# A change to a kernel

A Trainium2 kernel in Tile. Each change is traced through the code before it is run; then its result is given, and at the end why.

## The inputs

The reference program's inputs, by name, type and shape:

~~~text
x: float32 [4096, 256]
adj: float32 [4096, 4096]
L0_gnn_W: float32 [256, 256]
L0_gnn_a: float32 [128, 4]
L0_gnn_bias: float32 [1, 256]
L0_gnn_res_w: float32 [256, 256]
L0_gnn_res_b: float32 [256]
L1_gnn_W1: float32 [64, 256]
L1_gnn_W2: float32 [64, 64]
L1_gnn_W3: float32 [64, 256]
L1_gnn_U1: float32 [2, 256, 256]
L1_gnn_U2: float32 [2, 256, 256]
L1_gnn_ln_g: float32 [256]
L1_gnn_ln_b: float32 [256]
~~~

## The kernel

This version passes the check below. Parts that the changes do not touch are left out, as marked.

~~~python
from contextlib import ExitStack
import concourse.bass as bass
import concourse.tile as tile
from concourse import mybir
from concourse.masks import make_identity
from concourse._compat import with_exitstack
F32 = mybir.dt.float32
I32 = mybir.dt.int32
I16 = mybir.dt.int16
U8 = mybir.dt.uint8
BF16 = mybir.dt.bfloat16
F16 = mybir.dt.float16
# ... lines 13 to 16 left out
AX = mybir.AxisListType
PSUM = bass.MemoryType.PSUM
DRAM = bass.MemoryType.DRAM
P = 128
# ... lines 21 to 23 left out
DA = 64
STEPS = 2
# ... lines 26 to 33 left out
def rsqrt_of(nc, pool, var, eps, name):
    std = pool.tile(list(var.shape), F32, tag="std", name=f"std{name}")
    nc.scalar.activation(std, var, AF.Sqrt, bias=eps)
    def rest():
        r = pool.tile(list(var.shape), F32, tag="rstd", name=f"rstd{name}")
# ... lines 39 to 41 left out
def rsqrt_by_exp(nc, eng, pool, var, eps, name):
    def tiny(tag):
        return pool.tile(list(var.shape), F32, tag=tag, name=f"{tag}{name}")
# ... lines 45 to 63 left out
def tile_graph_layers(
    ctx: ExitStack,
    tc: tile.TileContext,
    x: bass.AP,
    xT: bass.AP,
    adjT: bass.AP,
    W: bass.AP,
    a: bass.AP,
    bias: bass.AP,
    res_w: bass.AP,
    res_b: bass.AP,
    W1T: bass.AP,
    W2T: bass.AP,
    W3T: bass.AP,
    U1T: bass.AP,
    U2T: bass.AP,
    ln_g: bass.AP,
    ln_b: bass.AP,
    out: bass.AP,
):
    nc = tc.nc
    N = x.shape[0]
    NT = N // P
    assert N <= 4096 and N % 1024 == 0
    nc.scalar.preload_act_table_set("natural_log_exp_and_others")
    const = ctx.enter_context(tc.tile_pool(name="const", bufs=1))
    dram = ctx.enter_context(tc.tile_pool(name="dram", bufs=1, space=DRAM))
# ... lines 91 to 94 left out
    feats = ctx.enter_context(tc.tile_pool(name="feats", bufs=1))
    def room(name, dtype=F32):
        return feats.tile([P, NT, D + 2], dtype, tag="xf", name=name)
    xf = room("xf")[:, :, : D + 1]
# ... lines 99 to 101 left out
    def keys(name, dtype=F32R):
        return const.tile([P, N], dtype, tag="kT", name=name)
    landing, kT = keys("landing", F32), []
    def load_weights():
        nc.sync.dma_start(w1, W1T.rearrange("(c p) a -> p c a", p=P))
        for k in range(2):
            nc.sync.dma_start(w2[:, k, :], W2T)
            nc.sync.dma_start(w3[:, :, k, :], W3T.rearrange("(c p) a -> p c a", p=P))
    x1_d = dram.tile([N, D], F32, name="x1_d")
# ... lines 111 to 117 stand in the diff
    adj32_d = dram.tile([N, N], F32, name="adj32_d")
    high_d = dram.tile([STEPS, N, D], F16, name="high_d")
    low_d = dram.tile([STEPS, N, D], F32, name="low_d")
    narrow = const.tile([P, 1], F32, name="narrow")
    graph_attention(
        tc, x, xT, adjT, W, a, bias, res_w, res_b, ident, eps, w3, landing,
        lambda: kT.append(keys("kT")) or kT[0], xf, x1_d, src_d, mask_d, adj_d, narrow, load_weights,
    )
# ... lines 126 to 132 stand in the diff
        xf = room("xf_again")[:, :, : D + 1]
        landing = keys("landing_again", F32)
        graph_attention(
            tc, x, xT, adjT, W, a, bias, res_w, res_b, ident, eps, w3, landing, None, xf, x1_d, src_d,
            mask_d, adj_d, None, None,
        )
        nucleus_general(
            tc, adjT, w1, w2, w3, landing, U1T, U2T, ln_g, ln_b, ident, eps, xf, x1_d, xf1_d, out
# ... lines 141 to 144 left out
def graph_attention(
    ctx, tc, x, xT, adjT, W, a, bias, res_w, res_b, ident, eps, w3, landing, keys, xf, x1_d, src_d,
    mask_d, adj_d, narrow, load_more,
):
    nc = tc.nc
    N = x.shape[0]
    NT = N // P
    NB = N // 512
    HN = N // 2
    HT = HN // P
    HB = HN // 512
    E_BUFS = 4
    MASK_BUFS = 9
    by_factors = narrow is not None
    one = ctx.enter_context(tc.tile_pool(name="g_one", bufs=1))
    two = ctx.enter_context(tc.tile_pool(name="g_two", bufs=2))
    ps_acc = ctx.enter_context(tc.tile_pool(name="g_acc", bufs=1, space=PSUM))
    ps = ctx.enter_context(tc.tile_pool(name="g_ps", bufs=5, space=PSUM))
    def shorten(b):
        rows, cols = slice(b * 512, (b + 1) * 512), slice(HN, N)
        nc.gpsimd.dma_start(adj_d[rows, cols], adjT[rows, cols])
    turn = one.tile([P, 1], U8, name="turn")
    nc.gpsimd.memset(xf[:, :, D : D + 1], 1.0)
# ... lines 168 to 182 left out
    for h in range(H):
        rows = slice((h % 2) * F, (h % 2 + 1) * F)
# ... lines 185 to 189 left out
    more = two.tile([P, 4, F], F32, tag="part", name="more").rearrange("p q f -> p (q f)")
    nc.sync.dma_start(added, bias.to_broadcast([P, D]))
    nc.sync.dma_start(more, res_b.to_broadcast([P, D]))
# ... lines 193 to 207 left out
    for c in range(2):
        cols = slice(c * P, (c + 1) * P)
# ... lines 210 to 215 left out
    top = one.tile([P, 1], F32, name="top")
# ... lines 217 to 223 left out
    def sources(half):
# ... lines 225 to 281 left out
        ext = two.tile([P, 4 * H], F32, tag="part", name="ext")
# ... lines 283 to 285 left out
        ext_all = two.tile([P, 4 * H], F32, tag="part", name="ext_all")
# ... lines 287 to 304 left out
    class Flat:
        def __init__(self):
            self.js = [j for j in range(NT) if j % 16 not in WITH_FLAT]
# ... lines 308 to 347 left out
    kept = []
    class Keys:
        def __init__(self, b):
            self.b = b
# ... lines 352 to 362 left out
        def copy(self):
# ... lines 364 to 368 left out
        def product(self):
# ... lines 370 to 386 left out
    class Head:
        def __init__(self, half, h):
            self.half, self.h, self.id = half, h, f"{half}_{h}"
            self.cols = slice(half * HN, (half + 1) * HN)
            self.t0 = half * HT
            self.oT, self.op, self.rest = {}, {}, {}
# ... lines 393 to 420 left out
        def add(self, b):
            part = self.op[b // 2][:, :, (b % 2) * F : (b % 2 + 1) * F]
            t = two.tile([P, 4, F], F32, tag="part", name=f"part{self.id}_{b}")
# ... lines 424 to 426 left out
            tiles = slice(self.t0 + b * 4, self.t0 + (b + 1) * 4)
# ... lines 428 to 433 left out
    class Piece:
        def __init__(self, head, j):
            self.head, self.j, self.id = head, j, f"{head.id}_{j}"
            self.rows = slice(j * P, (j + 1) * P)
            self.less = by_factors and j % 16 not in WITH_FLAT
# ... lines 439 to 441 left out
                self.adj = two.tile([P, HN], F32, tag="adj", name=f"adj{self.id}", bufs=3)
# ... lines 443 to 476 left out
                self.other = two.tile([P, HN], F32, tag="adj", name=f"other{self.id}", bufs=3)
# ... lines 478 to 503 left out
        def product(self):
# ... lines 505 to 510 left out
            parts = [
# ... lines 512 to 524 left out
    plan = []
    def at(time, part, *args):
        plan.append((time, len(plan), part, args))
    def carry_out():
        for _, _, part, args in sorted(plan, key=lambda e: e[:2]):
            part(*args)
        plan.clear()
    time = 0
# ... lines 533 to 535 left out
    at(-19.5, sources, 0)
    for t in range(NT):
# ... lines 538 to 540 left out
        late = 1.7 if by_factors else 0.02
        at(when + late, project_evict, t)
        at(when + late + 0.001, residual_evict, t)
    at(NT - 8 if by_factors else -17, sources, 1)
    at(NT + 20 if by_factors else -16, bounds)
    for head in heads:
        at(max(time - 12, -6), head.load)
        for j in range(NT):
# ... lines 549 to 561 left out
            at(time + 0.6, piece.product)
# ... lines 563 to 572 left out
        for b in range(HB):
            at(time + 4.9 + b, head.add, b)
            if head.h == H - 1:
# ... lines 576 to 578 left out
                if keys is None:
                    continue
                parts = Keys(head.half * HB + b)
                at(time + 8.5 + k, parts.transpose)
                at(time + 9.7 + k, parts.copy)
                at(time + 10.6 + k, parts.product)
                at(time + 11.8 + k, parts.evict)
                at(time + 12.3 + k, parts.evict_rest)
# ... lines 587 to 589 left out
    ):
        carry_out()
CHUNK = 128
TOP = 8
# ... lines 594 to 598 left out
ROUNDS = (3, 6)
SHARES = (4.0, 2.0)
START, SLOPE = 0.2, -2.65
ALONE = (0.04, 0.025)
SCALE = 2.0**11
TOL = 1e-5
FEW = 8
EASY = 28
HARD = 5
ROOM = HARD * P
# ... lines 609 to 615 stand in the diff
    NT = N // P
    NB = N // 512
    NC = N // CHUNK
    JC = 4
    one = ctx.enter_context(tc.tile_pool(name="f_one", bufs=1))
    two = ctx.enter_context(tc.tile_pool(name="f_two", bufs=2))
    big = ctx.enter_context(tc.tile_pool(name="f_big", bufs=3))
    tiny = ctx.enter_context(tc.tile_pool(name="f_tiny", bufs=3))
    ps = ctx.enter_context(tc.tile_pool(name="f_tr", bufs=5, space=PSUM))
    ps_one = ctx.enter_context(tc.tile_pool(name="f_ps", bufs=1, space=PSUM))
    us = []
    for k, u in enumerate((U1T, U2T)):
# ... lines 628 to 630 left out
        us.append(t)
    gb = one.tile([P, 2, D], F32, name="gb")
    nc.sync.dma_start(gb[:, 0, :], ln_g.to_broadcast([P, D]))
    nc.sync.dma_start(gb[:, 1, :], ln_b.to_broadcast([P, D]))
# ... lines 635 to 641 left out
    small = filled("small", 1e-6)
    ones = filled("ones", 1.0)
    def row(name, values):
        t = one.tile([P, len(values)], F32, name=name)
        for k, v in enumerate(values):
            nc.gpsimd.memset(t[:, k : k + 1], v)
        return t
    gains = [
        row(f"gains{n}", [down for _, down, _ in e] + [e[-1][2]]) for n, e in enumerate(EST)
    ]
    aims = [
        row(f"aims{n}", [aim for aim, _, _ in e] + list(SHARES) * n) for n, e in enumerate(EST)
    ]
    xa = one.tile([P, NT, D + 1], F32, name="xa")
    nc.gpsimd.memset(xa[:, :, D : D + 1], 1.0)
# ... lines 657 to 666 left out
    OWN = NT - EASY
    FIRST = OWN + HARD
# ... lines 669 to 675 left out
    def spare(length):
        nonlocal free
        part = w[:, free : free + length]
        free += length
        return part
    diags = [spare(FEW * P).rearrange("p (k c) -> p k c", k=FEW) for _ in range(2)]
    hx = spare(HARD * D).rearrange("p (b d) -> p b d", d=D)
    before = spare(P)
    every = spare(P)
    gathered = [
        p3[:, k * FEW * D : (k + 1) * FEW * D].rearrange("p (k d) -> p k d", d=D) for k in range(2)
    ]
    nc.gpsimd.memset(every, 1.0)
    nc.gpsimd.affine_select(
        before, every, pattern=[[1, P]], compare_op=ALU.is_gt, fill=0.0, base=0, channel_multiplier=-1
    )
    sums_before = [one.tile([P, FEW + 1], F32, name=f"sums_before{k}") for k in range(2)]
    for t in sums_before:
# ... lines 694 to 707 stand in the diff
    fits = one.tile([P, 1], F32, name="fits")
    def transposed(src, name):
        tp = ps.tile([P, 512], F32, tag="tr", name=f"tp_{name}")
        for c in range(2):
            nc.tensor.transpose(tp[:, c * P : (c + 1) * P], src[:, c * P : (c + 1) * P], ident)
        def copy():
            t = two.tile([P, 2, P], F32, tag="xt", name=f"t_{name}", bufs=3)
            nc.scalar.copy(t.rearrange("p c i -> p (c i)"), tp[:, : 2 * P])
            return t
        return copy
    class Parts:
        def __init__(self, n, i, src):
            self.n, self.i, self.src = n, i, src
        def first(self):
            name = f"{self.n}_{self.i}"
# ... lines 723 to 726 left out
        def second(self):
            nc.gpsimd.tensor_tensor(self.scaled, self.scaled, self.high, ALU.subtract)
            rows = slice(self.i * P, (self.i + 1) * P)
            nc.sync.dma_start(high_d[self.n, rows], self.high)
            nc.sync.dma_start(low_d[self.n, rows], self.scaled)
    def lengthen(i):
        rows = slice(i * P, (i + 1) * P)
        nc.scalar.dma_start(adj32_d[rows], adjT[rows])
    def load_parts(n):
        if n == 0:
            low.append(room("low", F32R))
# ... lines 738 to 740 left out
        for b in range(NB):
            rows, ts = slice(b * 512, (b + 1) * 512), slice(b * 4, (b + 1) * 4)
            for part, dram in ((high, high_d), (words, low_d)):
                nc.sync.dma_start(
                    part[:, ts, :D], dram[n, rows].rearrange("(q p) d -> p q d", p=P)
                )
    def keys(b):
        xt = []
        for c in range(2):
            tp = ps.tile([P, 512], F32, tag="tr", name=f"tpk{b}_{c}")
            for q in range(4):
                nc.tensor.transpose(
                    tp[:, q * P : (q + 1) * P], xa[:, b * 4 + q, c * P : (c + 1) * P], ident
                )
            t = two.tile([P, 512], F32, tag="at", name=f"xkt{b}_{c}", bufs=3)
            if c:
                nc.scalar.copy(t, tp)
            else:
                nc.vector.tensor_copy(t, tp)
            xt.append(t)
# ... lines 761 to 765 left out
        part = kT[:, b * 512 : (b + 1) * 512]
        nc.scalar.copy(part, kp)
        nc.vector.tensor_tensor(part[DA:], kp[DA:, :], part[DA:], ALU.subtract)
    class RowTile:
        def __init__(self, n, i, hard=None):
            self.n, self.i, self.hard = n, i, hard
            self.id = f"{n}_{i}" if hard is None else f"{n}_h{hard}"
            self.cur = xa if n else xf
            self.at = FIRST + i if n else i - EASY if hard is None else OWN + hard
            self.own = hx[:, hard, :] if hard is not None else self.cur[:, i, :]
            self.est = EST[n]
        def tiny(self, tag, cols=1, bufs=None):
            return tiny.tile([P, cols], F32, tag=tag, name=f"{tag}{self.id}", bufs=bufs)
        def front_transpose(self):
            self.xt_copy = transposed(self.own, f"x{self.id}")
# ... lines 781 to 783 left out
            qp = ps_one.tile([P, 512], F32, tag="misc", name=f"qp{self.id}")
# ... lines 785 to 789 left out
        def front_q1_copy(self):
            qp = self.qp1
            self.q1 = two.tile([DA, P], F32, tag="q1", name=f"q1_{self.id}", bufs=1)
            nc.scalar.copy(self.q1, qp[:DA, :P])
        def front_q(self):
            qp = ps_one.tile([P, 512], F32, tag="misc", name=f"qq{self.id}")
# ... lines 796 to 819 left out
        def tops(self, src, b):
# ... lines 821 to 825 left out
        def top(self):
# ... lines 827 to 832 left out
        def spread(self, k):
            cols = slice(k * N // 2, (k + 1) * N // 2)
# ... lines 835 to 842 left out
        def exp(self, k):
            cols = slice(k * N // 2, (k + 1) * N // 2)
# ... lines 845 to 851 left out
        def exp_cand(self):
# ... lines 853 to 899 left out
        def estimate_half(self):
            cols = self.p[:, N // 2 :]
# ... lines 902 to 934 left out
        def move(self, k):
            last = k == len(self.est) - 1
# ... lines 937 to 972 left out
        def lift(self):
# ... lines 974 to 978 left out
        def final(self):
# ... lines 980 to 982 left out
        def sort(self, k):
# ... lines 984 to 990 left out
            best = self.s[:, k * TOP : (k + 1) * TOP]
# ... lines 992 to 995 left out
        def edge(self):
# ... lines 997 to 1034 left out
        def select(self):
# ... lines 1036 to 1038 left out
        def cut(self, k):
            for c in range(k * NC // 4, (k + 1) * NC // 4):
                cols = slice(c * CHUNK, (c + 1) * CHUNK)
# ... lines 1042 to 1044 left out
            cols = slice(k * N // 4, (k + 1) * N // 4)
# ... lines 1046 to 1059 left out
            at = two.tile([P, 512], F32, tag="at", name=f"at{self.id}_{b}", bufs=3)
# ... lines 1061 to 1065 left out
        def product(self, b):
# ... lines 1067 to 1079 left out
            self.ax = two.tile([P, D + 1], F32, tag="rows", name=f"ax{self.id}", bufs=3)
# ... lines 1081 to 1101 left out
    class EasyTile(RowTile):
        def __init__(self, i):
            self.n, self.i, self.id = 0, i, f"e{i}"
            self.own, self.hard = xf[:, i, :], None
            self.k = i % 2
        def logits(self, b):
# ... lines 1108 to 1110 left out
            lp = self.lps[b] = ps.tile([P, 512], F32, tag="tr", name=f"lp{self.id}_{b}")
# ... lines 1112 to 1115 left out
        def best(self):
# ... lines 1117 to 1121 left out
        def find(self):
            self.ti = tiny.tile([P, FEW], mybir.dt.uint32, tag="ti", name=f"ti{self.id}")
            nc.vector.max_index(self.ti, self.tv, self.p)
        def mass_half(self, k):
            cols = slice(k * N // 2, (k + 1) * N // 2)
            nc.scalar.activation(
                junk_s, self.p[:, cols], AF.Exp, bias=self.ntop, accum_out=self.sums[:, k : k + 1]
            )
        def exps(self):
            self.pe = self.tiny("pe", FEW)
            nc.scalar.activation(self.pe, self.tv, AF.Exp, bias=self.ntop)
        def weights(self):
            sb = sums_before[self.k]
            nc.vector.tensor_tensor_scan(
                sb[:, 1:], self.pe, minus.to_broadcast([P, FEW]), 0.0, ALU.add, ALU.max
# ... lines 1137 to 1143 left out
            nc.vector.scalar_tensor_tensor(
                wt, sb[:, :FEW], goal, self.pe, ALU.is_lt, ALU.mult, accum_out=mass
            )
            nc.vector.tensor_scalar(
                is_hard[:, self.i : self.i + 1], sb[:, FEW:], goal, None, ALU.is_lt
# ... lines 1149 to 1152 left out
            nc.vector.tensor_tensor(
                self.diag,
                ident.rearrange("p (o c) -> p o c", o=1).to_broadcast([P, FEW, P]),
                wt.rearrange("p (k o) -> p k o", o=1).to_broadcast([P, FEW, P]),
                ALU.mult,
            )
        def gather(self, k):
            nc.gpsimd.indirect_dma_start(
                gathered[self.k][:, k, :],
                None,
                x1_d,
                bass.IndirectOffsetOnAxis(ap=self.ti[:, k : k + 1].bitcast(I32), axis=0),
            )
        def add(self):
            self.ap = ps_one.tile([P, 512], F32, tag="ap", name=f"ap{self.id}")
            for k in range(FEW):
                nc.tensor.matmul(
                    self.ap[:, :D],
                    self.diag[:, k, :],
                    gathered[self.k][:, k, :],
                    start=k == 0,
                    stop=k == FEW - 1,
                )
        def store(self):
            rows = two.tile([P, D + 1], F32, tag="rows", name=f"ax{self.id}", bufs=3)[:, :D]
# ... lines 1178 to 1215 stand in the diff
        )
    def load_xa(b):
        nc.sync.dma_start(
            xa[:, b * 4 : (b + 1) * 4, :D],
            xa1_d[b * 512 : (b + 1) * 512, :].rearrange("(q p) d -> p q d", p=P),
        )
    class Mix:
        def __init__(self, n, i):
            self.n, self.i, self.id = n, i, f"{n}_{i}"
            self.adj, self.in_parts = {}, True
        def load(self, jc):
            cols = slice(self.i * P, (self.i + 1) * P)
            def rows_of(src, dtype, length, tag, bufs):
                js = slice(jc * JC * P, (jc * JC + length) * P)
                t = two.tile(
                    [P, length, P], dtype, tag=tag, name=f"{tag}{self.id}_{jc}", bufs=bufs
                )
                nc.sync.dma_start(
                    t.bitcast(F32) if dtype == F32R else t,
                    src[js, cols].rearrange("(j p) i -> p j i", p=P),
# ... lines 1236 to 1244 left out
        def times(self, adj, j, start=False, stop=False):
            if self.in_parts:
                parts = [low[0][:, j, :], high[:, j, :]]
            else:
                parts = [xf[:, j, :]]
            for k, (a, part) in enumerate(zip(adj, parts)):
                nc.tensor.matmul(
# ... lines 1252 to 1255 left out
                    stop=stop and k == len(parts) - 1,
                )
        def mix(self, jc):
            if jc == 0:
                self.rp = ps_one.tile([P, 512], F32, tag="rp", name=f"rp{self.id}")
# ... lines 1261 to 1264 left out
        def evict(self):
            self.times([ident_r, ident8] if self.in_parts else [ident], self.i, stop=True)
            self.fx = two.tile([P, D + 1], F32, tag="rows", name=f"fx{self.id}", bufs=3)
            nc.scalar.copy(self.fx, self.rp[:, : D + 1])
        def done(self):
# ... lines 1270 to 1273 left out
            if self.n < STEPS - 1:
                nc.sync.dma_start(xf1_d[self.i * P : (self.i + 1) * P, :], rows)
                self.parts = Parts(1, self.i, rows)
                self.parts.first()
        def done_parts(self):
            if self.n < STEPS - 1:
                self.parts.second()
        def out_load(self):
            rows = slice(self.i * P, (self.i + 1) * P)
            self.xa2 = two.tile([P, D], F32, tag="xa2", name=f"xa2b{self.id}", bufs=1)
            nc.sync.dma_start(self.xa2, xa2_d[rows, :])
        def out_load_f(self):
            rows = slice(self.i * P, (self.i + 1) * P)
            self.xa2 = None
            self.xf1 = two.tile([P, D], F32, tag="xf1", name=f"xf1b{self.id}", bufs=1)
            nc.sync.dma_start(self.xf1, xf1_d[rows, :])
        def out_load_x(self):
            rows = slice(self.i * P, (self.i + 1) * P)
            self.res = two.tile([P, D], F32, tag="res", name=f"res{self.id}", bufs=2)
            nc.sync.dma_start(self.res, x1_d[rows, :])
        def out_transpose(self, k):
            src = xa[:, self.i, :D] if k == 2 else (self.xf1, self.fx[:, :D], None, self.xa2)[k]
# ... lines 1296 to 1298 left out
        def out_product(self, k):
            if k == 0:
                self.zp = ps_one.tile([P, 512], F32, tag="misc", name=f"zp{self.id}")
# ... lines 1302 to 1329 left out
            h = self.h
            nc.gpsimd.tensor_tensor(h, h, gb[:, 0, :], ALU.mult)
            nc.gpsimd.tensor_tensor(self.res, self.res, gb[:, 1, :], ALU.add)
            nc.gpsimd.tensor_tensor(h, h, self.res, ALU.add)
        def out_stats(self):
            self.stats("b")
        def out_store(self):
            self.scale()
            nc.sync.dma_start(out[self.i * P : (self.i + 1) * P, :], self.h)
    plan = []
    done = set()
    def each(name, *ks):
        return [(name, k) for k in ks]
    NEEDS = (
        dict(
            tops=lambda k: [("logits_evict", k[1])],
            top=lambda k: each("tops", *range(8)),
            exp=lambda k: each("tops", *range(8)) + each("spread", *k),
            exp_cand=lambda k: ["top"],
            scalars=lambda k: each("spread", 0, 1) + each("exp", 0, 1),
            scalars2=lambda k: ["scalars", "exp_cand"],
            estimate=lambda k: ["scalars2"] if k[0] == 0 else each("move", k[0] - 1),
            final=lambda k: ["lift"],
            sort=lambda k: ["final"] if k[0] == 0 else each("sort", k[0] - 1),
            edge=lambda k: each("sort", ROUNDS[0] - 1),
            select=lambda k: ["edge"],
            product_transpose=lambda k: ["select"],
        ),
        dict(
            top=lambda k: each("logits_evict", *range(8)),
            exp=lambda k: each("spread", *k),
            scalars=lambda k: each("spread", 0, 1) + each("exp", 0, 1),
            scalars2=lambda k: ["scalars"],
            estimate=lambda k: ["scalars2"] if k[0] == 0 else each("move", k[0] - 1),
            final=lambda k: ["lift"],
            tops=lambda k: ["final"],
            sort=lambda k: each("tops", *range(8)) if k[0] == 0 else each("sort", k[0] - 1),
            edge=lambda k: each("sort", ROUNDS[1] - 1),
            inside=lambda k: ["edge"],
            cut=lambda k: ["inside"],
            product_transpose=lambda k: each("cut", *range(4)),
        ),
    )
    BOTH = dict(
        logits=lambda k: ["front_q_rest"],
        spread=lambda k: ["top"],
        product_evict=lambda k: each("product", *range(8)),
        product_out=lambda k: ["product_evict"],
        best=lambda k: each("logits_evict", *range(8)),
        find=lambda k: ["best"],
        mass_half=lambda k: ["best"],
        exps=lambda k: ["best"],
        weights=lambda k: ["exps"] + each("mass_half", 0, 1),
        gather=lambda k: ["find"],
        add=lambda k: each("gather", *range(FEW)) + ["weights"],
        store=lambda k: ["add"],
        mix=lambda k: each("load", *k),
        evict=lambda k: each("mix", *range(8)),
        done=lambda k: ["evict"],
        out_transpose=lambda k: (["out_load_f"], ["done"], [], ["out_load"])[k[0]],
        out_sum=lambda k: each("out_product", 3) + ["out_load_x"],
# ... lines 1391 to 1394 left out
    def at(time, part, *args, does=None, needs=()):
        owner, name = getattr(part, "__self__", None), part.__name__
        mine = getattr(owner, "id", None)
        def key(entry):
            entry, k = (entry, ()) if isinstance(entry, str) else (entry[0], (entry[1],))
            return type(owner), mine, entry, k
        table = {**BOTH, **(NEEDS[owner.n] if isinstance(owner, RowTile) else {})}
        needs = list(needs)
        if owner is not None and name in table:
            needs += [key(entry) for entry in table[name](args)]
        own = (type(owner), mine, name, args[-1:] if name == "tops" else args)
        plan.append((time, len(plan), part, args, (does, own), needs))
    T1 = dict(tops=0.105, top=0.882, spread0=1.098, exp_cand=1.51, spread1=0.981, exp0=1.142, exp1=1.326, scalars=1.492, scalars2=1.591, est0=1.605, move0=1.71, est1=1.754, move1=1.853, lift=1.861, final=1.9, sort=1.985, edge=2.222, select=2.303, product=2.482, lag=0.234, out=0.381, qt=0.283, q1=0.498, q2=0.612, q3=0.68, space=0.114, apart=0.25, split=0.524, copy=0.037, block=0.001, late=0.001, qlate=0.004)
    T2 = dict(top=0.474, spread0=0.655, spread1=0.568, exp0=0.655, exp1=0.583, scalars=0.750, scalars2=0.774, est0=0.798, join0=0.810, move0=0.832, join1=0.945, move1=1.091, est2=1.179, join2=1.232, move2=1.461, lift=1.520, final=1.648, tops=1.651, sort=1.843, edge=1.977, inside=2.135, cut=2.221, product=2.354, lag=0.090, out=0.060, qt=-0.048, q1=0.440, q2=0.457, q3=0.528, space=0.067, apart=0.074, mix=0.576, copy=0.045, late=0.001, qlate=0.001, olate=0.001, block=0.001, gap=0.072)
    def carry_out():
        for _, _, part, args, does, needs in sorted(plan, key=lambda e: e[:2]):
            for need in needs:
                assert need in done, (does, need)
            part(*args)
            done.update(does)
        plan.clear()
    def place_product(t, time, T):
        space = T["space"]
        for k in range(8):
            at(time + k * space, t.product_transpose, k)
            at(time + k * space + T["late"], t.product_copy, k)
            at(min(time + k * space + T["lag"], time + 8 * space - 0.001), t.product, k)
        at(time + 8 * space + 0.001, t.product_evict)
        at(time + 8 * space + T["out"], t.product_out, does=("rows", t.id))
    def place_queries(t, time, T):
        at(time + T["qt"], t.front_transpose, needs=[("own", t.id)] if t.hard is not None else ())
        at(time + T["qt"] + T["qlate"], t.front_copy)
        at(time + T["q1"], t.front_q1)
        at(time + T["q1"] + T["qlate"], t.front_q1_copy)
        at(time + T["q2"], t.front_q)
        at(time + T["q2"] + T["qlate"], t.front_q_copy)
        at(time + T["q3"], t.front_q_rest)
    def place_mix(m, time, length):
        for jc in range(8):
            at(time + (jc - 3.5) * length / 8, m.load, jc)
            at(time + jc * (length - T2["gap"]) / 8 + T2["gap"], m.mix, jc, needs=[("parts", m.n)] if m.in_parts else ())
        at(time + length - 0.02, m.evict, does=("mixed", m.n, m.i))
        at(time + length + 0.12, m.done)
        at(time + length + 0.24, m.done_parts, does=("part", m.n + 1, m.i))
    def place_first(t, time):
        place_queries(t, time - 1, T1)
        for k in range(8):
            when = time + k // 2 * T1["apart"] + k % 2 * T1["block"]
            at(when + 0.01, t.logits, k, needs=[("eadd", i) for i in range(EASY if t.turn % 4 == 3 else 0)])
            at(when + T1["copy"], t.logits_evict, k)
            at(time + k // 2 * T1["apart"] + T1["tops"], t.tops, None, k)
        at(time + T1["top"], t.top)
        at(time + T1["spread0"], t.spread, 0)
        at(time + T1["exp_cand"], t.exp_cand)
        at(time + T1["spread1"], t.spread, 1)
        at(time + T1["exp0"], t.exp, 0)
        at(time + T1["exp1"], t.exp, 1)
        at(time + T1["scalars"], t.scalars)
        at(time + T1["scalars2"], t.scalars2)
        for k in range(len(EST[0])):
            at(time + T1[f"est{k}"], t.estimate, k)
            at(time + T1[f"est{k}"], t.join, k)
            at(time + T1[f"move{k}"], t.move, k)
        at(time + T1["lift"], t.lift, needs=[(RowTile, t.id, "move", (len(EST[0]) - 1,))])
        at(time + T1["final"], t.final, needs=[("w", t.before)] if t.before else ())
        for k in range(ROUNDS[0]):
            at(time + T1["sort"], t.sort, k, does=("w", t.id) if k == 0 else None)
        at(time + T1["edge"], t.edge)
        at(time + T1["select"], t.select)
        place_product(t, time + T1["product"], T1)
    def place_parts(i, time):
        parts = Parts(0, i, xf[:, i, :D])
# ... lines 1467 to 1473 stand in the diff
        for k in range(8):
            at(time + k * T["space"] + 0.005, t.logits, k)
            at(time + k * T["space"] + T["copy"], t.logits_evict, k)
        at(time + T["best"], t.best)
        at(time + T["find"], t.find)
        at(time + T["mass0"], t.mass_half, 0)
        at(time + T["mass1"], t.mass_half, 1)
        at(time + T["exps"], t.exps)
        free = [("eadd", t.i - 2)] if t.i > 1 else ()
        at(time + T["weights"], t.weights, does=("flags", t.i), needs=free)
        for k in range(FEW):
# ... lines 1485 to 1496 stand in the diff
            when = time + k // 2 * T2["apart"] + k % 2 * T2["block"]
            at(when + 0.01, t.logits, k)
            at(when + T2["copy"], t.logits_evict, k)
        at(time + T2["top"], t.top)
        for k in range(2):
            at(time + T2[f"spread{k}"], t.spread, k)
            at(time + T2[f"exp{k}"], t.exp, k)
        at(time + T2["scalars"], t.scalars)
        at(time + T2["scalars2"], t.scalars2)
        for k in range(len(EST[1])):
            if k:
                at(time + T2[f"move{k - 1}"] + 0.002, t.estimate_half, does=("est", t.id, k) if k == 1 else None)
            if k != 1:
                at(time + T2[f"est{k}"], t.estimate, k, does=("est", t.id, k))
            at(time + T2[f"join{k}"], t.join, k, does=("join", t.id, k), needs=[("est", t.id, k)])
            at(time + T2[f"move{k}"], t.move, k, needs=[("join", t.id, k)])
        at(time + T2["lift"], t.lift, needs=[("join", t.id, len(EST[1]) - 1), (RowTile, t.id, "move", (len(EST[1]) - 1,))])
        at(time + T2["final"], t.final, needs=[("w", f"1_{t.i - 1}")] if t.i else ())
        for b in range(8):
            at(time + T2["tops"], t.tops, w, b)
        for k in range(ROUNDS[1]):
            at(time + T2["sort"] + 0.018 * k, t.sort, k)
        at(time + T2["edge"], t.edge)
        at(time + T2["inside"], t.inside)
        for k in range(4):
            at(time + T2["cut"] + 0.04 * k, t.cut, k, does=("w", t.id) if k == 3 else None)
        place_product(t, time + T2["product"], T2)
    def place_out(m, time):
        at(time + 0.03, m.out_load, needs=[("rows", f"1_{m.i}")])
# ... lines 1526 to 1532 left out
        at(time + 0.54, m.out_norm)
        at(time + 0.74, m.out_stats)
        at(time + 0.92, m.out_store)
    mixes = [[Mix(n, i) for i in range(NT)] for n in range(STEPS)]
    first = list(mixes[0])
    engines = mybir.EngineType
    with tc.manual_schedule(
        engines={engines.PE, engines.Activation, engines.DVE, engines.Pool}
    ):
# ... lines 1542 to 1550 stand in the diff
        dense += [RowTile(0, i) for i in range(EASY + 3, NT)]
# ... lines 1552 to 1562 stand in the diff
        for b in range(EASY // 4):
            at(end + 3 + TE["xa"] + b * TE["xa_each"], load_xa, b, does=("xa", b), needs=[("rows", f"0_h{k}") for k in range(HARD)] + [("rows", f"e{i}") for i in range(4 * b, 4 * b + 4)])
        for k in range(3):
            first[0].in_parts = False
            place_mix(first.pop(0), TE["mix"] + TE["stretch"] * k, TE["stretch"])
        for s in (end, end + 1, end + 2):
            first[0].in_parts = False
            place_mix(first.pop(0), s + TE["tail"], 1)
        carry_out()
        for b in range(NB):
            at(-2 + b / NB, keys, b, needs=[("xa", b) if 4 * b < EASY else ("rows", f"0_{NT - 1}")])
        first[0].in_parts = False
        place_mix(first.pop(0), -2, 1)
        at(-0.8, load_parts, 0, does=("parts", 0), needs=[(kind, i) if kind == "long" else (kind, 0, i) for i in range(NT) for kind in ("part", "long")] + [("rows", t.id) for t in dense])
        for i in range(NT):
            place_second(RowTile(1, i), i)
        time = 0.0
        while first:
            place_mix(first.pop(0), time, T2["mix"])
            time += T2["mix"]
        at(time + 0.45, load_parts, 1, does=("parts", 1), needs=[("part", 1, i) for i in range(NT)] + [("mixed", 0, i) for i in range(NT)])
        time += 0.5
        free = 0.0
        for i, m in enumerate(mixes[1]):
            time = max(time, i + 3.4)
            place_mix(m, time, T2["mix"])
            time += T2["mix"]
# ... lines 1590 to 1592 left out
        carry_out()
# ... lines 1594 to 1597 left out
    nc.vector.tensor_tensor(all_m, all_m, all_e, ALU.subtract)
# ... lines 1599 to 1605 left out
    nc.vector.tensor_tensor(hard_ok, hard_ok, unused, ALU.max)
    nc.vector.tensor_copy(checks[:, SEARCHED:], fits)
    nc.vector.tensor_reduce(count, checks, AX.X, ALU.add)
    nc.vector.tensor_tensor(count, count, narrow, ALU.mult)
    cp = ps_one.tile([P, 512], F32, tag="misc", name="cp")
    nc.tensor.matmul(cp[:1, :1], count, ones, start=True, stop=True)
    nc.vector.tensor_scalar(
        flag[0:1, :], cp[:1, :1], -1.0, float((SEARCHED + 1) * P), ALU.mult, ALU.add
    )
@with_exitstack
def nucleus_general(
    ctx, tc, adjT, w1, w2, w3, kT, U1T, U2T, ln_g, ln_b, ident, eps, xf, x1_d, xf1_d, out
):
    nc = tc.nc
    N = out.shape[0]
    NT = N // P
    NB = N // 512
    JC = 4
    one = ctx.enter_context(tc.tile_pool(name="n_one", bufs=1))
    two = ctx.enter_context(tc.tile_pool(name="n_two", bufs=2))
    three = ctx.enter_context(tc.tile_pool(name="n_three", bufs=3))
    tiny = ctx.enter_context(tc.tile_pool(name="n_tiny", bufs=8))
    ps_lg = ctx.enter_context(tc.tile_pool(name="n_lg", bufs=2, space=PSUM))
    ps_tr = ctx.enter_context(tc.tile_pool(name="n_tr", bufs=2, space=PSUM))
    ps_one = ctx.enter_context(tc.tile_pool(name="n_ps", bufs=1, space=PSUM))
    us = []
    for k, u in enumerate((U1T, U2T)):
# ... lines 1633 to 1635 left out
        us.append(t)
    gb = one.tile([P, 2, D], F32, name="gb")
    nc.sync.dma_start(gb[:, 0, :], ln_g.to_broadcast([P, D]))
    nc.sync.dma_start(gb[:, 1, :], ln_b.to_broadcast([P, D]))
# ... lines 1640 to 1643 left out
    xa = one.tile([P, NT, D + 1], F32, name="xa")
    nc.gpsimd.memset(xa[:, :, D : D + 1], 1.0)
# ... lines 1646 to 1654 left out
    def keys(cur, n):
# ... lines 1656 to 1675 left out
    class RowTile:
        def __init__(self, n, i):
            self.n, self.i, self.id = n, i, f"{n}_{i}"
            self.cur = xa if n else xf
        def front_transpose(self):
            self.xt = transposed(self.cur[:, self.i, :], f"x{self.id}", "xt", 5)
        def front_q1(self):
            qp = ps_one.tile([P, 512], F32, tag="misc", name=f"qp{self.id}")
# ... lines 1684 to 1687 left out
            self.q1 = two.tile([DA, P], F32, tag="q1", name=f"q1_{self.id}", bufs=1)
            nc.scalar.copy(self.q1, qp[:DA, :P])
        def front_q(self):
            qp = ps_one.tile([P, 512], F32, tag="misc", name=f"qq{self.id}")
# ... lines 1692 to 1706 left out
        def front_exp(self):
            top = tiny.tile([P, 1], F32, tag="top", name=f"top{self.id}")
# ... lines 1709 to 1745 left out
        def select(self):
            edge = self.cand
# ... lines 1748 to 1761 left out
            keep = tie
            nc.vector.scalar_tensor_tensor(keep, rank, fit, side, ALU.subtract, ALU.is_lt)
            nc.gpsimd.tensor_tensor(self.p, self.p, keep, ALU.mult)
        def product(self):
# ... lines 1766 to 1774 left out
                at = three.tile([P, 512], F32, tag="at", name=f"at{self.id}_{b}")
# ... lines 1776 to 1794 left out
        def out_products(self):
            i, s = self.i, self.id
            self.res = two.tile([P, D], F32, tag="res", name=f"res{s}", bufs=3)
            nc.sync.dma_start(self.res, x1_d[i * P : (i + 1) * P, :])
            parts = [
# ... lines 1800 to 1804 left out
            self.zp = ps_one.tile([P, 512], F32, tag="misc", name=f"zp{s}")
# ... lines 1806 to 1839 left out
    def diffuse(pair):
        i0, s = pair[0].i, pair[0].id
        cols = slice(i0 * P, (i0 + 2) * P)
# ... lines 1843 to 1845 left out
            adj = two.tile([P, JC, 2 * P], F32, tag="adj", name=f"adj{s}_{jc}")
# ... lines 1847 to 1870 left out
    for n in range(STEPS):
        last = n == STEPS - 1
# ... lines 1873 to 1879 left out
        tiles = [RowTile(n, i) for i in range(NT)]
        t0 = tiles[0]
        for part in (
            t0.front_transpose, t0.front_q1, t0.front_q, t0.front_logits, t0.front_exp, t0.front_scale
        ):
# ... lines 1885 to 1888 left out
        for s in range(NT + 3):
            at = {}
            def place(k, part):
# ... lines 1892 to 1926 left out
def kernel(**inputs):
# ... lines 1928 to 1953 left out
    args = [
        nc.dram_tensor(k, a.shape, mybir.dt.from_np(a.dtype), kind="ExternalInput").ap()
        for k, a in arrays.items()
    ]
    args.append(nc.dram_tensor("out_y", x.shape, F32, kind="ExternalOutput").ap())
# ... lines 1959 to 1962 left out
~~~

## The check

Each version is built for the chip and then run in the instruction-level simulator with its race detector on. The run must end, and the outputs must be finite and agree with the reference within bounds. A version can fail by a data race, a semaphore race, a deadlock, NaN or inf, wrong values, a read of memory that it has not written, or a refusal by the build. The simulator fills memory that was never written with NaN and refuses most reads of bytes that still belong to an earlier tile. Tile gives a tile its slot at its first write; tiles of one tag take their slots in the order in which the code first writes them, while other ready work may be reordered; a deadlock over slots is found when the kernel is built.

## Change 1, to the kernel above

~~~diff
--- before.py
+++ after.py
@@ -111,7 +111,6 @@
     xf1_d = dram.tile([N, D], F32, name="xf1_d")
     xa2_d = dram.tile([N, D], F32, name="xa2_d")
     xa1_d = dram.tile([N + P, D], F32, name="xa1_d")
-    list_d = dram.tile([ROOM + P, 1], I32, name="list_d")
     src_d = dram.tile([2, H, N], F32, name="src_d")
     mask_d = dram.tile([N, N], U8, name="mask_d")
     adj_d = dram.tile([N, N], FP8, name="adj_d")
@@ -126,7 +125,7 @@
     flag = const.tile([P, 1], I32, name="flag")
     nucleus_layer(
         tc, adjT, adj_d, adj32_d, high_d, low_d, w1, w2, w3, kT[0], U1T, U2T, ln_g, ln_b, ident, eps,
-        xf, room, x1_d, xf1_d, xa2_d, xa1_d, list_d, narrow, flag, out,
+        xf, room, x1_d, xf1_d, xa2_d, xa1_d, narrow, flag, out,
     )
     missed = nc.values_load(flag[0:1, 0:1], min_val=0, max_val=2 * STEPS * N)
     with tc.If(missed != 0):
@@ -609,7 +608,7 @@
 @with_exitstack
 def nucleus_layer(
     ctx, tc, adjT, adj_d, adj32_d, high_d, low_d, w1, w2, w3, kT, U1T, U2T, ln_g, ln_b, ident, eps,
-    xf, room, x1_d, xf1_d, xa2_d, xa1_d, list_d, narrow, flag, out,
+    xf, room, x1_d, xf1_d, xa2_d, xa1_d, narrow, flag, out,
 ):
     nc = tc.nc
     N = out.shape[0]
@@ -694,14 +693,22 @@
         nc.gpsimd.memset(t[:, 0:1], 0.0)
     is_hard = one.tile([P, EASY], F32, name="is_hard")
     nc.gpsimd.memset(is_hard, 0.0)
-    ids = one.tile([P, EASY], I32, name="ids")
-    nc.gpsimd.iota(ids, pattern=[[P, EASY]], base=0, channel_multiplier=1)
-    dump = one.tile([P, 1], F32, name="dump")
-    nc.gpsimd.iota(dump, pattern=[[0, 1]], base=ROOM, channel_multiplier=1, allow_small_or_imprecise_dtypes=True)
-    slots = one.tile([P, EASY], I32, name="slots")
-    listed = one.tile([P, HARD], I32, name="listed")
-    nc.gpsimd.iota(listed, pattern=[[0, HARD]], base=N, channel_multiplier=1)
-    nc.sync.dma_start(list_d[:ROOM].rearrange("(b p) o -> p (b o)", p=P), listed)
+    BATCH = 7
+    def counted(name, pattern, base, step=0):
+        t = one.tile([P, pattern[0][1]], F32, name=name)
+        nc.gpsimd.iota(
+            t, pattern=pattern, base=base, channel_multiplier=step, allow_small_or_imprecise_dtypes=True
+        )
+        return t
+    ids = counted("ids", [[P, EASY]], 1, 1)
+    places = spare(P)
+    nc.gpsimd.iota(
+        places, pattern=[[1, P]], base=-ROOM, channel_multiplier=0, allow_small_or_imprecise_dtypes=True
+    )
+    steps = counted("steps", [[P, HARD - 1]], P - ROOM)
+    blocks = counted("blocks", [[1, HARD]], 0)
+    beyond = counted("beyond", [[0, 1]], N + 1, 1)
+    listed = one.tile([P, HARD], F32, name="listed")
     hard_ids = one.tile([P, HARD], I32, name="hard_ids")
     sources = one.tile([P, HARD], I32, name="sources")
     unused = one.tile([P, HARD], F32, name="unused")
@@ -1178,38 +1185,73 @@
             nc.scalar.activation(rows, self.ap[:, :D], AF.Copy, scale=self.rs)
             nc.sync.dma_start(xa1_d[self.i * P : (self.i + 1) * P, :], rows)
     class HardRows:
-        def __init__(self, part, parts):
-            self.tiles = range(part * EASY // parts, (part + 1) * EASY // parts)
-            self.last = part == parts - 1
+        def __init__(self, part):
+            self.tiles = range(part * BATCH, (part + 1) * BATCH)
+            self.cols = slice(part * BATCH, (part + 1) * BATCH)
+            self.last = part == EASY // BATCH - 1
             self.id = part
         def count(self):
             self.cp = ps_one.tile([P, 512], F32, tag="misc", name=f"hp{self.id}")
             nc.tensor.matmul(self.cp[:, :EASY], before, is_hard, start=True, stop=True)
             nc.tensor.matmul(self.cp[:, 32 : 32 + EASY], every, is_hard, start=True, stop=True)
         def place(self):
-            upto = tiny.tile([P, EASY], F32, tag="upto", name=f"upto{self.id}", bufs=1)
-            own = self.cp[:, 32 : 32 + EASY]
+            def small(tag, *dims):
+                t = tiny.tile([P, *dims], F32, tag=tag, name=f"{tag}{self.id}", bufs=1)
+                return t
+            upto, own = small("upto", EASY), self.cp[:, 32 : 32 + EASY]
             nc.vector.tensor_tensor_scan(
                 upto, own, minus.to_broadcast([P, EASY]), 0.0, ALU.add, ALU.max
             )
             if self.last:
                 nc.vector.tensor_scalar(fits, upto[:, EASY - 1 :], float(ROOM), None, ALU.is_le)
-            nc.vector.tensor_tensor(upto, upto, own, ALU.subtract)
-            nc.vector.tensor_tensor(upto, upto, self.cp[:, :EASY], ALU.add)
-            nc.vector.scalar_tensor_tensor(upto, upto, dump, is_hard, ALU.subtract, ALU.mult)
-            nc.vector.tensor_scalar(slots, upto, 0.0, dump, ALU.min, ALU.add)
-        def enter(self, t):
-            nc.gpsimd.indirect_dma_start(
-                list_d,
-                bass.IndirectOffsetOnAxis(ap=slots[:, t : t + 1], axis=0),
-                ids[:, t : t + 1],
-                None,
-            )
-    def load_list():
-        nc.sync.dma_start(hard_ids, list_d[:ROOM].rearrange("(b p) o -> p (b o)", p=P))
+            u = small("at", BATCH)
+            nc.vector.tensor_tensor(u, upto[:, self.cols], own[:, self.cols], ALU.subtract)
+            nc.vector.tensor_tensor(u, u, self.cp[:, self.cols], ALU.add)
+            nc.vector.scalar_tensor_tensor(
+                u, u, -float(ROOM), is_hard[:, self.cols], ALU.add, ALU.mult
+            )
+            nc.vector.tensor_scalar(u, u, 0.0, None, ALU.min)
+            def wide(t, n):
+                return t.rearrange("p (t o) -> p t o", o=1).to_broadcast([P, BATCH, n])
+            def tall(t, n):
+                return t.rearrange("p (o n) -> p o n", o=1).to_broadcast([P, BATCH, n])
+            passed = small("passed", BATCH, HARD - 1)
+            nc.vector.tensor_tensor(passed, wide(u, HARD - 1), tall(steps, HARD - 1), ALU.is_ge)
+            block = small("block", BATCH)
+            nc.vector.tensor_reduce(block, passed, AX.X, ALU.add)
+            nc.vector.scalar_tensor_tensor(u, block, -float(P), u, ALU.mult, ALU.add)
+            self.rows = hx.rearrange("p b d -> p (b d)")[:, : BATCH * P].rearrange(
+                "p (t c) -> p t c", c=P
+            )
+            nc.vector.tensor_tensor(self.rows, tall(places, P), wide(u, P), ALU.is_equal)
+            self.cells = small("cells", BATCH, HARD)
+            nc.vector.tensor_tensor(
+                self.cells, tall(blocks, HARD), wide(block, HARD), ALU.is_equal
+            )
+            nc.vector.tensor_tensor(
+                self.cells, self.cells, wide(ids[:, self.cols], HARD), ALU.mult
+            )
+        def enter(self):
+            for t in range(BATCH):
+                nc.tensor.matmul(
+                    self.cp[:, 64 : 64 + HARD],
+                    self.rows[:, t, :],
+                    self.cells[:, t, :],
+                    start=t == 0,
+                    stop=t == BATCH - 1,
+                )
+        def keep(self):
+            new = self.cp[:, 64 : 64 + HARD]
+            if self.id == 0:
+                nc.vector.tensor_copy(listed, new)
+            else:
+                nc.vector.tensor_tensor(listed, listed, new, ALU.add)
     def read_list():
-        nc.vector.tensor_scalar(sources, hard_ids, float(N - 1), None, ALU.min)
-        nc.vector.tensor_scalar(unused, hard_ids, float(N), None, ALU.is_ge)
+        nc.vector.tensor_scalar(sources, listed, -1.0, 0.0, ALU.add, ALU.max)
+        nc.vector.tensor_scalar(unused, listed, 0.5, None, ALU.is_lt)
+        far = tiny.tile([P, HARD], F32, tag="far", name="far", bufs=1)
+        nc.vector.tensor_scalar(far, unused, beyond, -1.0, ALU.mult, ALU.add)
+        nc.vector.tensor_tensor(hard_ids, listed, far, ALU.add)
     def load_hard(b):
         nc.gpsimd.indirect_dma_start(
             hx[:, b, :], None, x1_d, bass.IndirectOffsetOnAxis(ap=sources[:, b : b + 1], axis=0)
@@ -1467,7 +1509,7 @@
         at(time, parts.first)
         at(time + 0.06, parts.second, does=("part", 0, i))
         at(time + 0.1, lengthen, i, does=("long", i))
-    TE = dict(period=0.481, qt=-0.75, q1=-0.652, q2=-0.474, q3=-0.429, qlate=0.01, space=0.055, copy=0.011, best=0.511, find=0.629, mass0=0.991, mass1=0.94, exps=0.994, weights=1.26, gather=0.953, each=0.03, add=1.565, store=1.771, dense=0.282, listed=1.66, read=0.39, ranks=1.288, mix=0.5, stretch=3.808, parts=-0.034, xa=-0.394, xa_each=0.112, tail=0.005)
+    TE = dict(period=0.481, qt=-0.75, q1=-0.652, q2=-0.474, q3=-0.429, qlate=0.01, space=0.055, copy=0.011, best=0.511, find=0.629, mass0=0.991, mass1=0.94, exps=0.994, weights=1.26, gather=0.953, each=0.03, add=1.565, store=1.771, dense=0.282, ranks=1.288, mix=0.5, stretch=3.808, parts=-0.034, xa=-0.394, xa_each=0.112, tail=0.005, enter=0.25)
     def place_easy(t, time):
         T = TE
         place_queries(t, time, T)
@@ -1485,12 +1527,12 @@
             at(time + T["gather"] + k * T["each"], t.gather, k, needs=free)
         at(time + T["add"], t.add, does=("eadd", t.i))
         at(time + T["store"], t.store, does=("rows", t.id))
-    def place_hard(part, parts, time):
-        rows = HardRows(part, parts)
+    def place_hard(part, time):
+        rows = HardRows(part)
         at(time, rows.count, needs=[("flags", i) for i in rows.tiles])
-        at(time + 0.02, rows.place, does=("slots", part), needs=[("entered", i) for i in range(rows.tiles[0])])
-        for k, t in enumerate(rows.tiles):
-            at(time + 0.1 + TE["each"] * k, rows.enter, t, does=("entered", t), needs=[("slots", part)])
+        at(time + 0.02, rows.place)
+        at(time + TE["enter"], rows.enter)
+        at(time + TE["enter"] + 0.05, rows.keep, does=("kept", part))
     def place_second(t, time):
         place_queries(t, time - 1, T2)
         for k in range(8):
@@ -1542,9 +1584,8 @@
         E = TE["period"]
         for i in range(EASY):
             place_easy(EasyTile(i), i * E)
-        parts = 4
-        for part in range(parts):
-            place_hard(part, parts, (part + 1) * EASY // parts * E + TE["ranks"])
+        for part in range(EASY // BATCH):
+            place_hard(part, (part + 1) * BATCH * E + TE["ranks"])
         end = EASY * E
         dense = [RowTile(0, EASY + k) for k in range(3)]
         dense += [RowTile(0, None, k) for k in range(HARD)]
@@ -1552,11 +1593,10 @@
         for k, t in enumerate(dense):
             t.turn, t.before = k, k and dense[k - 1].id
             place_first(t, end + TE["dense"] + k)
-        listed_at = end + TE["listed"]
-        at(listed_at, load_list, does="list", needs=[("entered", i) for i in range(EASY)])
-        at(listed_at + TE["read"], read_list, does="read", needs=["list"])
+        listed_at = end + TE["ranks"] + TE["enter"] + 0.06
+        at(listed_at, read_list, does="read", needs=[("kept", k) for k in range(EASY // BATCH)])
         for b in range(HARD):
-            at(listed_at + TE["read"] + 0.01 + 0.03 * b, load_hard, b, does=("own", f"0_h{b}"), needs=["read"])
+            at(listed_at + 0.01 + 0.03 * b, load_hard, b, does=("own", f"0_h{b}"), needs=["read"])
         end += len(dense) + TE["dense"]
         for i in range(NT):
             place_parts(i, TE["parts"] + i * (end - 1) / NT)
~~~

### Trace

1. The diff, hunk by hunk.
- Hunks 1 to 3: DRAM tile `list_d` and its argument are removed.
- Hunk 4: `slots`, `dump`, the I32 `listed` and its DMA go. New are `BATCH = 7` and the F32 iotas `ids`, `steps`, `blocks`, `beyond` (pool `f_one`). `places = spare(P)` takes 128 more words of `w`; `listed` becomes F32.
- Hunk 5: `place` builds one-hot `rows` in a view of `hx` and `cells` in new `tiny` tags with bufs=1. `enter` becomes 7 matmuls into `cp[:, 64:69]`, tag `misc`. `keep` sums into `listed`. `read_list` derives `sources`, `unused`, `hard_ids`.
- Hunk 6: `TE` loses `listed`, `read`, gains `enter=0.25`.
- Hunk 7: `place_hard` schedules count, place, enter, keep; place loses its `needs`.
- Hunks 8, 9: 4 parts as before; `read_list` and `load_hard` move earlier.

2. Index arithmetic, ROOM = 640. For a hard row, `u` = exclusive count of earlier tiles + earlier partitions − 640 = slot − 640. For an easy row `is_hard` is 0, so u = 0; overflow is clamped to 0 by `ALU.min`. `steps` = −512, −384, −256, −128.
- Slot 0: u = −640, block 0, matches `places[0]` = −640.
- Slot 300: u = −340, block 2, u becomes −596, column 44; 2·128 + 44 = 300.
- Slot 639: u = −1, block 4, u becomes −513, column 127.
- Easy row: u = 0, block 4, u becomes −512; `places` ends at −513, so the row is all zero.
The matmul gives out[c, b] = Σ rows[p, c]·cells[p, b], one nonzero term, id + 1 ≤ 27·128 + 127 + 1 = 3584. Partition c, column b matches the old `(b p)` layout. A used entry gives `hard_ids` = listed − 1 and `sources` the same. An unused entry gives N + 1 + p − 1 = N + p as before, and `sources` = 0 where it was N − 1; both are valid rows of `x1_d`. The values agree.

3. PSUM bits. The second `count` matmul with `start=True` clears bits, not data, so columns 0:28 stay readable, as the Trainium skill page "PSUM — Partial Sum Buffer" states. `enter` opens one group with `start=t == 0` on columns 64:69, disjoint from 0:28 and 32:60. No second group enters that bank while `hp` is live. Operands: `tensor_tensor(u, upto[...], own[...])`, `tensor_tensor(u, u, self.cp[...])` and `tensor_tensor(listed, listed, new)` each take one PSUM input. All operands start at partition 0.

4. Writers before readers. `rows` is 7·128 = 896 words; `hx` holds 5·D words, and two 128-column transposes per row give D = 256, so 1280. All 896 are written by `is_equal` before `enter` reads them. `listed` is first written by `keep` of part 0. `load_hard` overwrites `hx` after the last `enter` in code order, on the same tile `w`, so the write-after-read is tracked. `places` extends `free` by 128; the size of `w` is in lines 657 to 666, which are left out. `final` of the first dense tile, which may write `w`, stands at end + 0.282 + 1.9 = 15.65, after the last `place` at 14.776.

5. The lifetime of `hp`. `ps_one` is `bufs=1`, so tag `misc` has one bank, shared by `hp`, `qp` and `qq`, and later by `zp` and `cp`. Before the change `hp` lived from `count` at t to `place` at t + 0.02. Now its last reader is `keep` at t + 0.30, and `enter` writes it at t + 0.25. All four engines are under `tc.manual_schedule` with PE and DVE named, and `carry_out` emits in time order. Question: is another `misc` tile first written inside (t, t + 0.25)?

6. The times. `place_easy` calls `place_queries(t, time, T)` with time = 0.481·i, so `front_q1` stands at 0.481·i − 0.652 and `front_q` at 0.481·i − 0.474.
- Part 0: t = 7·0.481 + 1.288 = 4.655, enter 4.905, keep 4.955. Tile 11 has time 5.291: `front_q1` at 4.639, `front_q1_copy` at 4.649, `front_q` at 4.817, its copy at 4.827. Order: qp(e11), its copy, `count`, `place` 4.675, qq(e11) 4.817, `enter` 4.905.
- Part 1: t = 8.022; tile 18 has time 8.658, `front_q` at 8.184, before enter 8.272.
- Part 2: t = 11.389; tile 25 has time 12.025, `front_q` at 11.551, before enter 11.639.
- Part 3: t = 14.756, enter 15.006. The second dense tile has time 13.468 + 0.282 + 1 = 14.75, queries from 13.75: q1 14.248, q2 14.362; the third starts q1 at 15.248. This window is clear.
In the old code 4.817 lay after the last use at 4.675, which explains why one bank sufficed.

7. Following part 0 to its end. `front_q` takes `qp = ps_one.tile([P, 512], F32, tag="misc", name=f"qq{self.id}")`; `EasyTile` inherits it and its printed lines do not override it. The matmul lines of `front_q` (796 on) are left out; the tile is a PSUM product tile read by `front_q_copy`. Its first write needs the single slot, which `hp0` holds from 4.655. The release of `hp0` depends on all accessors, among them the 7 `enter` matmuls and `keep`. The first write of qq(e11) is emitted at 4.817, ahead of `enter` at 4.905 on PE. The Trainium skill page "TensorE: Matmul & The Clock Gate" states that matmuls start and finish in program order; only weight loads are pulled ahead. So qq waits for the release, the release waits for `keep`, `keep` waits for `enter`, and `enter` stands behind qq on PE.

8. Can reordering break the cycle? `enter` needs only `rows` and `cells` from `place`, so a free scheduler could lift it ahead of qq. The block is a manual schedule over PE, with `at` times setting the emitted order, and the `needs` asserts guard that order. The placing is fixed by hand here, and it puts the slot request first. How strictly `manual_schedule` binds the order is the open point of the finding.

9. Remaining places. `upto`, `at`, `passed`, `block`, `cells` have bufs=1; each is last used by 0.25 after `count`, while parts lie 3.367 apart, so no slot wait forms. `read_list` at 13.468 + 1.288 + 0.25 + 0.06 = 15.066 follows the last `keep` at 15.056, so the assert holds. `load_hard` 0 at 15.076 precedes `front_transpose` of the first hard tile at 13.75 + 3 − 1 + 0.283 = 16.033. The removed DMAs carried only waits on `list_d` and `slots`, both gone. SBUF growth is under 0.5 KiB a partition.

10. Weighing. Values, PSUM bits and first writes close in steps 2 to 4. The one fault shown is the stretched life of `hp` on the one-slot tag `misc`, crossed by `front_q` of tiles 11, 18 and 25 on PE. A deadlock over slots is found at build, before any run. The forecast is a deadlock at part 0; a pass would require the scheduler to move `enter` ahead of qq(e11).

Verdict before the run: it deadlocks (chance of passing: 17 in 100).

### Result

The version deadlocked.

~~~text
DeadlockException: Deadlock detected!
Tile short0_7_4_12440 (needed by I-12441, InstDMACopy from kernel.py::1275) is waiting for a slot of tag 'short' of pool 'f_two' (bufs=2); all of that tag's slots are held by short0_7_0_12415, short0_7_2_12421.
Tile res1_2_20989 (needed by I-20990, InstDMACopy from kernel.py::1335) is waiting for a slot of tag 'res' of pool 'f_two' (bufs=2); all of that tag's slots are held by res1_0_20121, res1_1_20700.
Tile low_12384 (needed by I-12387, InstDMACopy from kernel.py::751) is waiting for a slot of tag 'xf' of pool 'feats' (bufs=1); all of that tag's slots are held by xf_71.
Tile adj0_1_4_7267 (needed by I-7268, InstDMACopy from kernel.py::1275) is waiting for a slot of tag 'adj' of pool 'f_two' (bufs=3); all of that tag's slots are held by adj0_1_1_6918, adj0_1_2_7034, adj0_1_3_7144.
Tile qqe11_7340 (needed by I-7341, InstMatmult from kernel.py::803) is waiting for a slot of tag 'misc' of pool 'f_ps' (bufs=1); all of that tag's slots are held by hp0_7295.
If the tiles on a line above must be live at the same time, raise bufs= for their tag or give some of them another tag.
  line 1999, in kernel: with tile.TileContext(nc) as tc:
~~~

## Trying a fix

Step 7 found it: qqe11_7340, wanted by matmul I-7341, waits for the one `misc` slot held by hp0_7295. A repair must emit `keep` within 0.162 of `count`; `enter=0.08` does so for parts 0 to 2. Another bank would exceed PSUM's eight.

~~~diff
--- before.py
+++ after.py
@@ -1510,5 +1510,5 @@
         at(time + 0.06, parts.second, does=("part", 0, i))
         at(time + 0.1, lengthen, i, does=("long", i))
-    TE = dict(period=0.481, qt=-0.75, q1=-0.652, q2=-0.474, q3=-0.429, qlate=0.01, space=0.055, copy=0.011, best=0.511, find=0.629, mass0=0.991, mass1=0.94, exps=0.994, weights=1.26, gather=0.953, each=0.03, add=1.565, store=1.771, dense=0.282, ranks=1.288, mix=0.5, stretch=3.808, parts=-0.034, xa=-0.394, xa_each=0.112, tail=0.005, enter=0.25)
+    TE = dict(period=0.481, qt=-0.75, q1=-0.652, q2=-0.474, q3=-0.429, qlate=0.01, space=0.055, copy=0.011, best=0.511, find=0.629, mass0=0.991, mass1=0.94, exps=0.994, weights=1.26, gather=0.953, each=0.03, add=1.565, store=1.771, dense=0.282, ranks=1.288, mix=0.5, stretch=3.808, parts=-0.034, xa=-0.394, xa_each=0.112, tail=0.005, enter=0.08)
     def place_easy(t, time):
         T = TE
~~~

In part 0 `enter` now stands at 4.735 and `keep` at 4.785, ahead of `front_q` at 4.817; parts 1 and 2 have the same margin of 0.032. Part 3 ends at 14.886, before `read_list` at 14.896, and `load_hard` follows at 14.906, after the last use of `rows`. No tile is added. The remaining risk is a fault that the deadlock hid, above all in the layout of `w`, whose lines are left out. Chance of passing: 85 in 100.

The patched version passed the check.

The run confirms that ending `hp` before the next `front_q` cures the fault, all parts of the change kept; on a chip it was not run. "A repair must emit `keep` within 0.162 of `count`" is too strong: shifting the query times could serve too. What is given up is distance: `enter` stands 0.06 after `place` instead of 0.23, so the PE work placed between the two positions now stands behind it.

## Why change 1 failed

A slot is freed only after every accessor of its tile, and a manually scheduled engine keeps the placed order, so a first write that needs the slot may not stand, on its engine, ahead of a remaining accessor of the slot's holder or of work that such an accessor waits for. Before the change `place` was the last use of `hp`, ahead of the next `front_q`; the change adds `enter` behind that `front_q` on PE. The other four waits are likely consequences.

On a chip. The build stops while the instructions are being ordered, so no program exists and nothing reaches a chip.

The trace in hindsight. One sentence of step 9 is false against the diff, without bearing on the deadlock: besides `list_d` and `slots`, the removed DMAs also read `listed` and `ids` and wrote `hard_ids`. Steps 5 to 7 decided it. The result settles the doubt of step 8: `enter` was not lifted ahead of the query matmul. Step 7 rested on the left-out matmul of `front_q`, which the message confirms. Step 4 rested on left-out lines for the size of `w` and on a guess that `final` writes it; the patched version passed with that layout unchanged. The crossings at tiles 18 and 25 follow from the arithmetic, but the message does not name them.

To carry over. When a change adds later accessors to a tile whose tag has bufs=1 inside a manual schedule, list every first write of that tag between the tile's first write and its new last access. One that stands ahead of a remaining accessor on the same engine, or of work that such an accessor waits for, closes a cycle. With more slots the same holds for a first write that finds all of them held, if it stands so for every holder.
